# A change to a kernel

A Trainium2 kernel in raw Bass. Each change is traced through the code before it is run; then its result is given, and at the end why.

## The inputs

From the reference program:

~~~python
kernel_name = 'mk_flamingo_gated_d2_seqx_r8_370c61'
~~~

The reference program's inputs, by name, type and shape:

~~~text
x: float32 [64, 64, 128]
ctx_1024: float32 [64, 64, 128]
g_xattn: float32 [2]
g_ffn: float32 [2]
L0_xattn_wq_w: float32 [128, 128]
L0_xattn_wq_b: float32 [128]
L0_xattn_wk_w: float32 [128, 128]
L0_xattn_wk_b: float32 [128]
L0_xattn_wv_w: float32 [128, 128]
L0_xattn_wv_b: float32 [128]
L0_xattn_wo_w: float32 [128, 128]
L0_xattn_wo_b: float32 [128]
L0_ffn_Wg: float32 [128, 8]
L0_ffn_W1: float32 [8, 128, 256]
L0_ffn_W2: float32 [8, 128, 256]
L0_ffn_W3: float32 [8, 256, 128]
L1_xattn_w_sim: float32 [384]
L1_xattn_b_sim: float32 [1]
L1_xattn_W_qv: float32 [512, 128]
L1_xattn_b_qv: float32 [128]
L1_ffn_Wg: float32 [8, 128]
L1_ffn_bg: float32 [8]
L1_ffn_W1: float32 [8, 64, 128]
L1_ffn_W2: float32 [8, 128, 64]
~~~

## The kernel

This version passes the check below. Parts that the changes do not touch are left out, as marked.

~~~python
from contextlib import ExitStack
import numpy as np
import concourse.bass as bass
from concourse import mybir
F32 = mybir.dt.float32
BF16 = mybir.dt.bfloat16
F32R = mybir.dt.float32r
U32 = mybir.dt.uint32
ACT = mybir.ActivationFunctionType
ALU = mybir.AluOpType
AX = mybir.AxisListType.X
P = 128
D = 128
L = 64
NH = 16
DH = D // NH
NG = 4
HG = NH // NG
# ... lines 19 to 22 left out
TOKENS = 64 * L
# ... lines 24 to 28 left out
PACK = 10
# ... lines 30 to 37 left out
CH = TOKENS // P
UA = CH // 2
UH = UA // HALVES
UT = UH + 3
U4 = CH // 4
# ... lines 43 to 50 stand in the diff
    0, 128, 132, 134, 142, 144, 272, 288, 352, 354, 356, 358)
C_N = C_BD + 2 * NB
R_BO, R_BQV, R_BG = 0, 128, 256
R_N = 264
def constants():
# ... lines 56 to 58 left out
    c[p, C_KM + (p % 32) // DH] = 1
# ... lines 60 to 70 left out
    half = PACK // 2
# ... lines 72 to 74 left out
    far = np.zeros((2, P + 4 * P), np.float32)
# ... lines 76 to 81 left out
def flamingo(nc, x, ctx_tok, ctx_t, wq, wk, wv, wo, cols, rows, gates, consts, far,
             f0_wg, f0_w12, f0_w3, wqv, f1_wg, f1_w1, f1_w2, out):
    with ExitStack() as stack:
        def sb(name, shape, dt=F32):
            return stack.enter_context(nc.sbuf_tensor(name, shape, dt))
        def sem(name):
            return stack.enter_context(nc.semaphore(name))
        xs = sb("xs", [P, CH, D])
        ln = sb("ln", [P, CH, 2])
        cst = sb("cst", [P, C_N])
        colv = sb("colv", [P, 6])
        rowv = sb("rowv", [P, R_N])
        rsum = sb("rsum", [P, 2, D])
        rpart = sb("rpart", [P, 3, 2, D], BF16)
        rbias = sb("rbias", [P, 2, D], BF16)
        gate = sb("gate", [P, 5])
        tg = sb("tg", [P, 4])
        bvb = sb("bvb", [P, P])
        farf = sb("farf", [2, 5 * P])
        farb = sb("farb", [2, 5 * P], BF16)
        half = sb("half", [P, 4])
        stat = sb("stat", [P, 2, 4, 6])
        mv = sb("mv", [P, 2, 4, 2])
        ve = sb("ve", [P, 2, 4])
        wq_s, wk_s, wv_s, wo_s = (sb(n, [P, D]) for n in ("wq_s", "wk_s", "wv_s", "wo_s"))
        wv_eo = sb("wv_eo", [P, 2, D])
        bqs = sb("bqs", [P, 1])
        bkm = sb("bkm", [P, HG])
        xn = sb("xn", [P, 2, 4, D])
        cT = sb("cT", [P, 2, 4 * P])
        xT = sb("xT", [P, 2, 4 * P])
        QK = sb("QK", [P, U4, 4 * P])
        QT = QK[:, 0:U4 // 2, :].rearrange("p u (a t) -> p (u a) t", t=2 * P).rearrange("p (s g) t -> p s g t", s=2)
        Kb = QK[:, U4 // 2:U4, :].rearrange("p u (a t) -> p (u a) t", t=2 * P).rearrange("p (s g) t -> p s g t", s=2)
# ... lines 116 to 123 left out
        f0g_s = sb("f0g_s", [P, E])
# ... lines 125 to 209 left out
        def xc(u):
            return (xT[:, 0, :], xT[:, 1, :], PT[:, 2, :], PT[:, 3, :])[u % UG]
# ... lines 212 to 215 left out
        ident = cst[:, C_ID:C_ID + P]
        iota = cst[:, C_IO:C_IO + E]
        bank = [stack.enter_context(nc.psum_tensor(f"bank{i}", [P, 512], F32)) for i in range(8)]
# ... lines 219 to 226 stand in the diff
        zeroed = sem("zeroed")
# ... lines 228 to 235 stand in the diff
                names[name] = sem(name)
            return names[name]
        START_AT_ONE = {
# ... lines 239 to 245 stand in the diff
                eng.sem_inc(S(name), 1)
        block = stack.enter_context(nc.Block())
        x_v = x.rearrange("(t p) c -> p t c", p=P)
        out_v = out.rearrange("(t p) c -> p t c", p=P)
        ctx_v = ctx_tok.rearrange("(t p) c -> p t c", p=P)
# ... lines 251 to 257 stand in the diff
            with eng.Fori(0, turns) as i:
                for s in range(2):
                    body(i * 2 + (first + s), s, ahead)
            for u in range(first + 2 * turns, units):
# ... lines 262 to 267 stand in the diff
            with eng.Fori(0, (behind - loop) // 2) as i:
                for k in range(2):
                    it(i * 2 + (loop + k), (loop + k) % 2)
            for u in range(behind, end):
                it(u, u % 2)
        def wait(eng, semaphore, value):
            if not isinstance(value, int) or value > 0:
                eng.wait_ge(semaphore, value)
        def blocks(eng, step, first, last):
            with eng.Fori(0, last - first) as i:
                for q in range(TURN):
# ... lines 279 to 295 stand in the diff
            sp.dma_start(f1g_s[:], f1_wg).then_inc(ld_f1, 16)
            sp.dma_start(f1w1_s[:], f1_w1).then_inc(ld_f1, 16)
            sp.dma_start(f1w2_s[:], f1_w2).then_inc(ld_f1, 16)
            def half_sent(h):
                sp.wait_ge(zeroed, 16 * E * HALVES)
                sp.wait_ge(S("tails"), 16 * E * (h + 1))
                sp.wait_ge(S("table"), h + 1)
                for i in range(2):
                    sp.wait_ge(sent_s[i], 32 * UH * (h + 1))
            def first_of(t):
                return sp.value_load(table[0:1, 1, t:t + 1], min_val=0, max_val=HALVES * ROWS - P)
            def b_load(t, r):
                sp.dma_start(xb[:, t % 4, :], sent[bass.ds(r, P), :]).then_inc(ld_b[t % 4], 16)
            def c_tokens(u):
                sp.wait_ge(S("a_s"), NG * UA)
                sp.dma_start(QK[:, u, :].rearrange("p (c d) -> p c d", d=D), ctx_v[:, 4 * u:4 * u + 4, :]).then_inc(ld_cC, 16)
            def c_columns(u):
                sp.wait_ge(S("a_pt"), NG * UA)
                sp.dma_start(ctxT[:, u, :], ctx_t[:, 4 * P * u:4 * P * (u + 1)]).then_inc(ld_cC, 16)
            for u in range(UA - 2):
                sp.wait_ge(S("a_v"), u + 1)
                sp.dma_start(cT[:, u % 2, 0:2 * P], ctx_t[:, 2 * P * (u + 2):2 * P * (u + 3)]).then_inc(ld_cT[u % 2], 16)
                if u == 1:
                    sp.wait_ge(fill, 11)
                    for h in range(HALVES):
                        for e in range(E):
                            r = h * ROWS + E * REGION + P * e
                            sp.dma_start(sent[r:r + P, :], zero[:]).then_inc(zeroed, 16)
# ... lines 324 to 327 left out
            for t in range(4, NB):
# ... lines 329 to 331 left out
                sp.wait_ge(S("b_xt"), t - 3)
# ... lines 333 to 335 left out
                if 10 <= t < 10 + 4 * U4 and t % 4 == 2:
                    c_columns((t - 10) // 4)
                if 10 <= t < 10 + 4 * U4 and t % 4 == 0:
                    c_tokens((t - 10) // 4)
            with sp.Fori(0, U4, 1) as u:
                sp.wait_ge(S("d_x"), 1 + u * 4 + 4)
                sp.dma_start(out_v[:, bass.ds(u * 4, 4), :], xs[:, bass.ds(u * 4, 4), :]).then_inc(S("stored"), 16)
            sp.wait_ge(S("stored"), 16 * U4)
        @block.gpsimd
        def _(pool):
            start_at_one(pool, "gpsimd")
            for c, value in enumerate((EPS, 1.0, -0.5, float(np.e))):
                nc.gpsimd.memset(half[:, c:c + 1], value).then_inc(fill, 1)
            nc.gpsimd.memset(rbias[:], 0.0).then_inc(fill, 1)
            nc.gpsimd.memset(wv_eo[:], 0.0).then_inc(fill, 1)
            nc.gpsimd.memset(zero[:], 0.0).then_inc(fill, 1)
            nc.gpsimd.memset(onb[:], 1.0).then_inc(fill, 1)
# ... lines 353 to 359 stand in the diff
                h = k % 2
                nc.gpsimd.tensor_tensor(ve[:, h, 0:n], mv[:, h, 0:n, 1], half[:, 0:1].to_broadcast([P, n]), ALU.add).then_inc(S(f"ve{k // 3}"), 1)
                pool.wait_ge(S(f"ve{k // 3}"), stats_units[k] + u + 1)
                nc.gpsimd.tensor_copy(ln[:, bass.ds(u * n, n), 0], mv[:, h, 0:n, 0])
                nc.gpsimd.tensor_tensor(ln[:, bass.ds(u * n, n), 1], ve[:, h, 0:n], half[:, 2:3].to_broadcast([P, n]), ALU.pow).then_inc(S(f"ln{k}"), 1)
            def second_weight(k, u, n):
                pool.wait_ge(S("dif"), gated[k] + u + 1)
                nc.gpsimd.tensor_tensor(pe2[:, 0:n], half[:, 3:4].to_broadcast([P, n]), dif[:, 0:n], ALU.pow).then_inc(S("second"), 1)
            def send(u, s, behind=None):
                wait_alone(pool, S("r_row"), u + 1)
                rows = xr_end if isinstance(u, int) and u == UA - 1 else xr[:, s]
                for k in range(2):
                    for c in range(2):
                        if behind:
                            pool.wait_ge(S("b_xt"), behind[2 * k + c])
                        nc.gpsimd.indirect_dma_start(sent, bass.IndirectOffsetOnAxis(ap=rowu[:, s, 2 * k + c:2 * k + c + 1], axis=0),
                                                     rows[:, c, :], None).then_inc(sent_s[s], 16)
            def fetch(u, columns, *behind):
# ... lines 378 to 383 left out
                for i, j in enumerate(columns):
                    if u < UG:
                        pool.wait_ge(S("b_xt"), NBH + 5 + 35 * (8 * u + j) // 32)
                    else:
# ... lines 388 to 394 stand in the diff
                pool.wait_ge(S("w12_h"), e + 1)
                nc.gpsimd.tensor_tensor(f0w12_l[:, bass.ds(e, 1), :], f0w12_s[:, bass.ds(e, 1), :], f0w12_h[:, bass.ds(e, 1), :],
                                        ALU.subtract).then_inc(S("w12_l"), 1)
# ... lines 398 to 408 left out
            with pool.Fori(0, E // 2) as i:
# ... lines 410 to 440 left out
            def low_part(u):
                pool.wait_ge(S("d_xhs"), u + 1)
                nc.gpsimd.tensor_tensor(xTl[:, u % 2, :], xT[:, u % 2, :], xTh[:, u % 2, :], ALU.subtract).then_inc(S("d_xls"), 1)
# ... lines 444 to 478 left out
            for u in range(UG, U4):
                low_part(u)
                second_weight(3, u, 4)
                if u < U4 - 2:
                    rstd(3, u + 2, 4)
# ... lines 484 to 506 stand in the diff
            def a_pts(u, g):
                a.wait_ge(S("a_pt"), u * 4 + (g + 1))
                if g == 0:
                    a.wait_ge(S("a_pv"), 1 + u)
                nc.scalar.activation(PT[:, g, :], bank[6 + g % 2][:], ACT.Copy).then_inc(S("a_pts"), 1)
# ... lines 512 to 519 stand in the diff
            def it_a(u, s):
                if not isinstance(u, int):
                    a.wait_ge(ld_f0, 32)
                    nc.scalar.activation(f0w12_h[:, bass.ds(u - 3, 1), :], f0w12_s[:, bass.ds(u - 3, 1), :], ACT.Copy).then_inc(S("w12_h"), 1)
                if has(u):
                    a_pts(u, 0)
# ... lines 526 to 532 stand in the diff
                if has(u):
                    a_pts(u, 2)
                    a_pts(u, 3)
# ... lines 536 to 542 stand in the diff
                    a_exp(u + 1, 1 - s, 3)
            pipelined(a, it_a, -3, 3, UT, UA)
# ... lines 545 to 563 left out
            def c_xts(u):
                a.wait_ge(S("c_xt"), u + 1)
                wait(a, S("c_y"), u - 3)
                nc.scalar.activation(xc(u), bank[5][:], ACT.Copy).then_inc(S("c_xts"), 1)
            def c_e3(u):
                a.wait_ge(S("c_xt"), u + 1)
                nc.scalar.activation(e3[:], bank[5][:], ACT.Identity, bias=colv[:, W2S:W2S + 1],
                                     scale=colv[:, W3S:W3S + 1]).then_inc(S("c_e3"), 1)
            def c_exp(u, s):
                a.wait_ge(S("c_nmx"), u + 1)
                for k in range(4):
                    last = nc.scalar.activation(Pc[:, s, k, :], bank[S_BANK[u // UG]][:, P * k:P * (k + 1)], ACT.Exp,
                                                bias=nmx[:, k:k + 1], accum_out=sm[:, s, k:k + 1])
# ... lines 577 to 591 left out
            def d_xts(u):
                a.wait_ge(S("d_xt"), u + 1)
                nc.scalar.activation(xT[:, u % 2, :], bank[5][:], ACT.Copy).then_inc(S("d_xts"), 1)
# ... lines 595 to 614 left out
            for t in range(NB + 3):
# ... lines 616 to 624 left out
                if t == 8:
                    a.wait_ge(ld_f1, 48)
# ... lines 627 to 641 left out
            def d_gelu(u, k):
                a.wait_ge(S("d_h"), u * 4 + (k + 1))
                wait(a, S("d_hgg"), u * 4 + k)
                nc.scalar.activation(hg[:, k % 2, :], bank[(S_BANK[u // UG], 2)[k % 2]][:], ACT.Gelu).then_inc(S("d_gelu"), 1)
            def d_hts(u, k):
                a.wait_ge(S("d_ht"), 1 + u * 4 + (k + 1))
                wait(a, S("d_y"), u * 4 + k)
# ... lines 649 to 678 left out
        def _(v):
            start_at_one(v, "vector")
            def sums(k, u, n):
                wait_alone(v, S(f"mv{k}"), 1 + u * n)
                if k:
                    wait_alone(v, S(WRITTEN[k]), 1 + (u + 1) * WRITES[k])
                for c in range(n):
                    nc.vector.bn_stats(stat[:, k % 2, c, :], xs[:, u * n + c, :]).then_inc(S(f"bn{k // 3}"), 1)
            def moments(k, u, n):
                wait_alone(v, S(f"ln{k}"), 1 + u)
                wait_alone(v, S(f"bn{k // 3}"), CH * (k % 3) + u * n + n)
                for c in range(n):
                    nc.vector.bn_aggr(mv[:, k % 2, c, :], stat[:, k % 2, c, :]).then_inc(S(f"mv{k}"), 1)
# ... lines 692 to 694 left out
            def norm(u, n, dst, signal, k=0):
                if k:
                    v.wait_ge(S(f"ln{k}"), 2 + u)
                for c in range(n):
                    last = nc.vector.tensor_scalar(dst[:, c, :], xs[:, u * n + c, :], ln[:, u * n + c, 0:1],
                                                   ln[:, u * n + c, 1:2], ALU.subtract, ALU.mult)
                last.then_inc(S(signal), 1)
# ... lines 702 to 718 stand in the diff
                                             cst[:, C_VM:C_VM + 2].unsqueeze(1).unsqueeze(1).to_broadcast([P, 4, NH // 2, 2]))
            last.then_inc(prep, 1)
# ... lines 721 to 727 stand in the diff
            nc.vector.tensor_scalar(rowv[:, R_BO:R_BO + D], rowv[:, R_BO:R_BO + D], tg[:, 0:1], None, ALU.mult).then_inc(prep, 1)
            for e in range(2):
                last = nc.vector.tensor_copy(wv_eo[:, e, :].rearrange("p (h e d) -> p h e d", e=2, d=DH)[:, :, e, :],
                                             wv_s[:].rearrange("p (h e d) -> p h e d", e=2, d=DH)[:, :, e, :])
# ... lines 732 to 746 stand in the diff
            def a_vs(u, s):
                v.wait_ge(S("a_v"), u + 1)
# ... lines 749 to 755 left out
            def a_sub(u, s, g):
                v.wait_ge(S("a_max"), u * 4 + (g + 1))
                nc.vector.tensor_tensor(Pr[:, s, g, :].rearrange("p (m k) -> p m k", k=L), scores(g),
                                        mx[:, g, :].unsqueeze(2).to_broadcast([P, 8, L]), ALU.subtract).then_inc(S("a_sub"), 1)
# ... lines 760 to 762 left out
            def a_nrm(u):
                v.wait_ge(S("a_rec"), u + 1)
                o = bank[5][:, 0:NH * 18].rearrange("p (m c) -> p m c", c=18)
                nc.vector.tensor_tensor(att[:].rearrange("p (m e d) -> p m e d", e=2, d=DH),
                                        o[:, :, 0:16].rearrange("p m (e d) -> p m e d", e=2),
                                        rec[:].unsqueeze(3).to_broadcast([P, NH, 2, DH]), ALU.mult).then_inc(S("a_nrm"), 1)
            def a_x(u):
                v.wait_ge(S("a_y"), u + 1)
                xu = xs[:, bass.ds(u * 2, 2), :] if not isinstance(u, int) else xs[:, 2 * u:2 * u + 2, :]
                nc.vector.tensor_tensor(xu, bank[2][:, 2 * P:4 * P].rearrange("p (c d) -> p c d", d=D), xu, ALU.add).then_inc(S("a_x"), 1)
            def logits(k, u, n, scores):
                v.wait_ge(S("lgp"), gated[k] + u + 1)
                if k == 3:
                    nc.vector.tensor_tensor(lg[:, 0:n, :], scores, rowv[:, R_BG:R_BG + E].unsqueeze(1).to_broadcast([P, n, E]),
                                            ALU.add).then_inc(S("lgs"), 1)
# ... lines 778 to 783 left out
            def experts(k, u, n):
                v.wait_ge(S("top"), gated[k] * 2 + u * n + n)
                nc.vector.tensor_tensor(dif[:, 0:n], top[:, 0:n, 1], top[:, 0:n, 0], ALU.subtract).then_inc(S("dif"), 1)
# ... lines 787 to 791 left out
            def one_hot(k, u, n):
                v.wait_ge(S("idf"), gated[k] + u + 1)
                for h in range(2):
                    nc.vector.tensor_tensor(oh[:, h, 0:n, :], iota.unsqueeze(1).to_broadcast([P, n, E]),
                                            idf[:, 0:n, h:h + 1].to_broadcast([P, n, E]), ALU.is_equal).then_inc(S("oh"), 1)
            def denominator(k, u, n):
                v.wait_ge(S("second"), gated[k] + u + 1)
                nc.vector.tensor_scalar(den[:, 0:n], pe2[:, 0:n], 1.0, None, ALU.add).then_inc(S("den"), 1)
# ... lines 800 to 802 left out
            def first_weight(k, u, n, g, factor, w1):
                v.wait_ge(S("den"), gated[k] * 2 + u * 2 + 2)
                nc.vector.tensor_scalar(w1, den[:, 0:n], tg[:, g:g + 1], factor, ALU.mult, ALU.mult).then_inc(S("w"), 1)
            def second_weight(k, u, n, w1, w2):
                v.wait_ge(S("w"), gated[k] * 2 + u * 2 + 1)
                nc.vector.tensor_tensor(w2, w1, pe2[:, 0:n], ALU.mult).then_inc(S("w"), 1)
# ... lines 809 to 812 left out
            def r_mask(w):
                v.wait_ge(S("oh"), w * 2 + 2)
                nc.vector.tensor_tensor(chosen[:], oh[:, 0, 0:2, :], oh[:, 1, 0:2, :], ALU.add).then_inc(S("r_m"), 1)
            def r_pos(w):
# ... lines 817 to 820 left out
                nc.vector.tensor_tensor(pos[:], bank[3][:, RK:RK + 2 * E].rearrange("p (c e) -> p c e", e=E),
                                        run[:].unsqueeze(1).to_broadcast([P, 2, E]), ALU.add).then_inc(S("r_pos"), 1)
            def r_own(w):
                v.wait_ge(S("r_pos"), w + 1)
                nc.vector.tensor_tensor(ohp[:], oh[:, :, 0:2, :], pos[:].unsqueeze(1).to_broadcast([P, 2, 2, E]), ALU.mult).then_inc(S("r_ohp"), 1)
# ... lines 826 to 841 left out
            def t_count(h):
# ... lines 843 to 846 left out
                if h == 0:
                    v.wait_ge(S("tail"), 1)
                    nc.vector.tensor_copy(run[:], cst[:, C_RG + E:C_RG + 2 * E]).then_inc(S("r_new"), 1)
# ... lines 850 to 877 left out
            def t_first(h):
# ... lines 879 to 883 left out
                nc.vector.scalar_tensor_tensor(first_row[:, h:h + 1], ej[:], float(REGION), cn[:], ALU.mult, ALU.add).then_inc(S("t_col"), 1)
# ... lines 885 to 902 left out
            def back_shift(h):
                stepped()
                then(nc.vector.tensor_tensor(eqd[:], eqd[:], shift[:, h, :].unsqueeze(1).to_broadcast([P, 4 * UH, E]), ALU.mult))
            def back_row(h):
                stepped()
                then(nc.vector.tensor_reduce(bkf[:], eqd[:], AX, ALU.add))
                stepped()
                nc.vector.tensor_tensor(half_of(back, h), half_of(kept_row, h), bkf[:], ALU.add).then_inc(S("back"), 1)
            def kept_weight(w, k):
                return kept_w[:, bass.ds(w, 1), 2 * k:2 * k + 2].rearrange("p a c -> p (a c)")
            def it_a(u, s):
                if isinstance(u, int) and u == UT:
                    t_count(0)
                if isinstance(u, int) and u == UT + 1:
                    t_read(0)
                if has(u - 3):
                    r_pos(u - 3)
                    denominator(1, u - 3, 2)
                    r_own(u - 3)
# ... lines 922 to 934 stand in the diff
                if has(u - 2):
                    r_ln(u - 2, s)
# ... lines 937 to 940 left out
                if isinstance(u, int) and u == UT:
# ... lines 942 to 944 left out
                if isinstance(u, int) and u == UT:
# ... lines 946 to 948 left out
                if isinstance(u, int) and u == UT:
# ... lines 950 to 964 left out
                if isinstance(u, int) and u == UT:
# ... lines 966 to 977 left out
                    experts(1, u - 2, 2)
                if has(u - 1):
# ... lines 980 to 985 stand in the diff
                    r_mask(u - 2)
# ... lines 987 to 993 stand in the diff
                    v.wait_ge(S("b_xts"), t + 1)
                    nc.vector.tensor_tensor(xbl[:, k, :], bank[4][:, 0:P], xbh[:, k, :], ALU.subtract).then_inc(S("b_xls"), 1)
                if first >= 1 and last >= -1:
# ... lines 997 to 999 left out
                    nc.vector.tensor_tensor(act[:, 1 - k, :], sil[:, 1 - k, :], bank[1 - k][:, HID:2 * HID], ALU.mult).then_inc(S("b_act"), 1)
# ... lines 1001 to 1038 left out
            def c_nmx(u):
                v.wait_ge(S("c_rmx"), u + 1)
                nc.vector.tensor_scalar(nmx[:], rmx[:], -1.0, None, ALU.mult).then_inc(S("c_nmx"), 1)
                nc.vector.tensor_scalar(mcol[:], rmx[:], gate[:, 4:5], None, ALU.add).then_inc(S("c_mcol"), 1)
# ... lines 1043 to 1047 left out
            def c_bsub(u):
                v.wait_ge(S("c_bm"), u + 1)
                nc.vector.tensor_tensor(brow[:], maxima(u), bm[:].unsqueeze(2).to_broadcast([4, 2, L]), ALU.subtract).then_inc(S("c_bsub"), 1)
            def c_bs(u):
                v.wait_ge(S("c_bexp"), u + 1)
                nc.vector.tensor_reduce(bs[:], brow[:], AX, ALU.add).then_inc(S("c_bs"), 1)
# ... lines 1054 to 1056 left out
            def c_wrow(u):
                v.wait_ge(S("c_bs"), u * 2 + 2)
                nc.vector.tensor_tensor(wrow[:].rearrange("p (b l) -> p b l", l=L), brow[:],
                                        br[:].unsqueeze(2).to_broadcast([4, 2, L]), ALU.mult).then_inc(S("c_wrow"), 1)
            def c_wbd(u):
                v.wait_ge(S("c_wt"), u + 1)
                nc.vector.tensor_tensor(wbd[:], bank[OWN_BANK[u // UG]][:, 4:8].unsqueeze(2).to_broadcast([P, 4, 2]),
                                        cst[:, C_BI:C_BI + 2].unsqueeze(1).to_broadcast([P, 4, 2]), ALU.mult).then_inc(S("c_wbd"), 1)
# ... lines 1065 to 1067 left out
            def c_ehc(u, s):
                v.wait_ge(S("c_hcs"), u + 1)
                nc.vector.tensor_tensor(ehc[:, s, :].rearrange("p (b l) -> p b l", l=L),
                                        xc(u).rearrange("p (b l) -> p b l", l=L),
                                        hc[:].unsqueeze(2).to_broadcast([P, 8, L]), ALU.mult).then_inc(S("c_ehc"), 1)
# ... lines 1073 to 1335 left out
            for end in (UG, U4):
# ... lines 1337 to 1340 left out
                norm(first + 1, 4, xn[:, 1], "d_ln", 3)
# ... lines 1342 to 1350 left out
                    it_d(u, end)
        @block.tensor
# ... lines 1353 to 1360 stand in the diff
                last.then_inc(S(done), 1)
# ... lines 1362 to 1370 stand in the diff
                for b in range(4):
                    for e in range(2):
                        last = mm(bank[5][L * e:L * (e + 1), P * b:P * (b + 1)], cT[:, s, L * b:L * (b + 1)],
                                  wv_eo[:, e, :], start=True, stop=True)
                last.then_inc(S("a_v"), 1)
# ... lines 1376 to 1386 stand in the diff
                        t = P * p + L * b
                        last = mm(bank[g % 2][L * b:L * (b + 1), 256 * p:256 * (p + 1)], QT[:, s, g, t:t + L],
                                  Kb[:, s, :, t:t + L], start=True, stop=True)
                last.then_inc(S("a_s"), 1)
            def a_pt(u, s, g):
                pe.wait_ge(S("a_exp"), u * 4 + (g + 1))
                wait(pe, S("a_pts"), u * 4 + g)
                transposes("a_pt", bank[6 + g % 2], lambda c: Pr[:, s, g, P * c:P * (c + 1)], 4)
            def a_pv(u, s, g):
# ... lines 1396 to 1398 left out
                for p in range(2):
                    for h in range(2):
                        for b in range(2):
                            m = (p * 8 + 2 * g + h) * 18
                            c = P * (2 * p + h) + L * b
                            last = mm(bank[5][L * b:L * (b + 1), m:m + 18], PT[:, g, c:c + L],
# ... lines 1405 to 1420 left out
            def r_x(w, s):
                pe.wait_ge(S("r_ln"), w + 1)
                pe.wait_ge(S("r_run"), w + 1)
                rows = xr_end if isinstance(w, int) and w == UA - 1 else xr[:, s]
                transposes("r_xt", bank[3], lambda c: rows[:, c, :], 2)
            def r_lg(w):
                pe.wait_ge(S("r_xts"), w + 1)
                for c in range(2):
                    last = mm(bank[3][:, 2 * P + E * c:2 * P + E * (c + 1)], xT[:, 1, P * c:P * (c + 1)], f0g_s[:], start=True, stop=True)
                last.then_inc(S("lgp"), 1)
            def r_rank(w):
                pe.wait_ge(S("r_m"), w + 1)
                of = [bank[3][:, RK + E * c:RK + E * (c + 1)] for c in range(3)]
                mm(of[0], upb[:], chosen[:, 0, :], start=True, stop=True)
                mm(of[1], onb[:], chosen[:, 0, :], start=True, stop=False)
                mm(of[1], upb[:], chosen[:, 1, :], start=False, stop=True)
                mm(of[2], onb[:], chosen[:, 0, :], start=True, stop=False)
                mm(of[2], onb[:], chosen[:, 1, :], start=False, stop=True).then_inc(S("r_rank"), 1)
            def t_row(h):
                n = NW if h == 0 else NB - NW
                pe.wait_ge(S("t_col"), h + 1)
                mm(bank[3][0:1, TB:TB + NBH], first_row[:, h:h + 1], cst[:, C_ID + h * NBH:C_ID + (h + 1) * NBH], start=True, stop=True)
                for k in range(2):
# ... lines 1444 to 1457 stand in the diff
                    a_v(u, s)
                if has(u + 1):
# ... lines 1460 to 1466 stand in the diff
                if has(u - 2):
                    r_x(u - 2, s)
                if has(u):
# ... lines 1470 to 1477 stand in the diff
                    a_y(u - 1)
                if has(u - 2):
                    r_lg(u - 2)
                if has(u + 1):
                    a_s(u + 1, 1 - s, 3)
                if has(u):
                    a_pv(u, s, 0)
                    a_pv(u, s, 1)
                    a_pv(u, s, 2)
                    a_pv(u, s, 3)
                if isinstance(u, int) and u == UT:
                    pe.wait_ge(S("lgs"), u - 1)
                    t_row(0)
            pipelined(pe, it_a, -3, 3, UT, UA)
            pe.wait_ge(S("table"), 1)
            pe.wait_ge(ld_f0, 32)
# ... lines 1494 to 1505 left out
            def b_step(t):
# ... lines 1507 to 1513 left out
                if first >= 1 and last >= -1:
# ... lines 1515 to 1519 left out
                    mm(bank[1 - k][:], xbl[:, 1 - k, :], high, start=False, stop=True).then_inc(S("b_hg"), 1)
# ... lines 1521 to 1731 left out
def kernel(**inputs):
# ... lines 1733 to 1735 left out
    consts, far = constants()
# ... lines 1737 to 1766 left out
~~~

## The check

Each version is built for the chip and then run in the instruction-level simulator with its race detector on. The run must end, and the outputs must be finite and agree with the reference within bounds. A version can fail by a data race, a semaphore race, a deadlock, NaN or inf, wrong values, a read of memory that it has not written, or a refusal by the build. The simulator fills memory that was never written with NaN and refuses most reads of bytes that still belong to an earlier tile. The race detector takes semaphore waits and drains, with what follows from them, as order. Queue order serves between TensorE's matmuls and transposes, except in the row-tile case below; on another engine it does not order a compute instruction's write after an earlier compute instruction's read, whatever the distance. It also counts as data races, when nothing orders them, two engines on one PSUM bank and 32-partition quadrant, reads included; two matmuls from different row tiles of one tiling mode into one bank and quadrant; and two Pool instructions in which different Q7 cores both read or both write the same 16 partitions, the cores being counted from each operand's start partition. A wait on an engine's compute instruction covers its earlier compute instructions. Most reads of SBUF or PSUM bytes last written under another tensor's name are refused, padding included.

## Change 1, to the kernel above

~~~diff
--- before.py
+++ after.py
@@ -43,8 +43,8 @@
 UG = U4 // HALVES
 S_BANK, OWN_BANK = (7, 3), (3, 7)
 LG_FIRST = 2
-X_FIRST = (0, 4, 12, 20, CH)
-stats_units = {0: 0, 1: U4, 2: U4 + UA, 3: 0}
+X_FIRST = (0, 2, 4, 12, CH)
+stats_units = {0: 1, 1: U4 + 1, 2: U4 + UA + 1, 3: 0}
 gated = {1: 0, 3: UA}
 BQ, BK, BV, W1S, W2S, W3S = range(6)
 C_ID, C_KM, C_VM, C_IO, C_BI, C_UP, C_RG, C_TR, C_P, C_RW, C_MK, C_BD = (
@@ -219,8 +219,8 @@
         sent = nc.dram_tensor("sent", (HALVES * ROWS, D), F32, kind="Internal").ap()
         done = [nc.dram_tensor(f"done{h}", (NBH * P, D), F32, kind="Internal").ap() for h in range(HALVES)]
         ld_x = [sem(f"ld_x{i}") for i in range(4)]
-        ld_small, ld_attn, ld_f0g, ld_f0, ld_c, ld_f1 = (
-            sem(n) for n in ("ld_small", "ld_attn", "ld_f0g", "ld_f0", "ld_c", "ld_f1"))
+        ld_first, ld_small, ld_attn, ld_f0, ld_c, ld_f1 = (
+            sem(n) for n in ("ld_first", "ld_small", "ld_attn", "ld_f0", "ld_c", "ld_f1"))
         ld_cT = [sem(f"ld_cT{i}") for i in range(2)]
         ld_cC = sem("ld_cC")
         sent_s = [sem(f"sent{i}") for i in range(2)]
@@ -228,8 +228,7 @@
         ld_b = [sem(f"ld_b{i}") for i in range(4)]
         st_b = [sem(f"st_b{i}") for i in range(4)]
         back_s = [sem(f"back{i}") for i in range(3)]
-        fill, prep, prep_pe, prep_act, prep_b0 = (
-            sem(n) for n in ("fill", "prep", "prep_pe", "prep_act", "prep_b0"))
+        fill, prep, prep_pe, prep_act = (sem(n) for n in ("fill", "prep", "prep_pe", "prep_act"))
         names = {}
         def S(name):
             if name not in names:
@@ -239,7 +238,7 @@
             "vector": ("a_x", "a_nrm", "c_x", "c_sum", "d_hgg", "d_x", "mv0", "mv1", "mv2", "mv3"),
             "scalar": ("a_pts", "d_gelu", "d_hts"),
             "tensor": ("a_pv", "d_ht", "d_y"),
-            "gpsimd": ("ln0", "ln1", "ln2", "ln3"),
+            "gpsimd": ("ln1", "ln2", "ln3"),
         }
         def start_at_one(eng, which):
             for name in START_AT_ONE[which]:
@@ -251,7 +250,7 @@
         def wait_alone(eng, semaphore, value):
             if not isinstance(value, int):
                 eng.compute_val(value)
-            eng.wait_ge(ld_small, 80)
+            eng.wait_ge(ld_small, 64)
             eng.wait_ge(semaphore, value)
         def skewed(eng, units, first, ahead, body):
             turns = (units - first - ahead) // 2
@@ -262,6 +261,8 @@
                 body(u, (u - first) % 2, units - 1 - u)
         def has(u, units=UA):
             return not isinstance(u, int) or 0 <= u < units
+        def begun(u):
+            return isinstance(u, int) and u <= -2
         def pipelined(eng, it, first, loop, behind, end):
             for u in range(first, loop):
                 it(u, u % 2)
@@ -279,17 +280,22 @@
                     step(i * TURN + (TURN * first + q), q, TURN, 4)
         @block.sync
         def _(sp):
-            sp.dma_start(xs[:, 0:4, :], x_v[:, 0:4, :]).then_inc(ld_x[0], 16)
-            sp.dma_start(cst[:], consts).then_inc(ld_small, 16)
-            sp.dma_start(colv[:], cols).then_inc(ld_small, 16)
-            sp.dma_start(rowv[:], rows.partition_broadcast(P)).then_inc(ld_small, 16)
-            sp.dma_start(gate[:], gates.partition_broadcast(P)).then_inc(ld_small, 16)
-            sp.dma_start(farf[:], far).then_inc(ld_small, 16)
-            for s in range(2):
-                sp.dma_start(cT[:, s, 0:2 * P], ctx_t[:, 2 * P * s:2 * P * (s + 1)]).then_inc(ld_cT[s], 16)
-            for i in range(1, 4):
+            def x_load(i):
                 some = slice(X_FIRST[i], X_FIRST[i + 1])
                 sp.dma_start(xs[:, some, :], x_v[:, some, :]).then_inc(ld_x[i], 16)
+            def first_columns(s):
+                sp.dma_start(cT[:, s, 0:2 * P], ctx_t[:, 2 * P * s:2 * P * (s + 1)]).then_inc(ld_cT[s], 16)
+            x_load(0)
+            sp.dma_start(cst[:], consts).then_inc(ld_first, 16)
+            first_columns(0)
+            x_load(1)
+            first_columns(1)
+            sp.dma_start(gate[:], gates.partition_broadcast(P)).then_inc(ld_small, 16)
+            x_load(2)
+            sp.dma_start(rowv[:], rows.partition_broadcast(P)).then_inc(ld_small, 16)
+            sp.dma_start(farf[:], far).then_inc(ld_small, 16)
+            sp.dma_start(f0g_s[:], f0_wg).then_inc(ld_small, 16)
+            x_load(3)
             sp.dma_start(f0w12_s[:], f0_w12).then_inc(ld_f0, 16)
             sp.dma_start(f0w3_s[:], f0_w3).then_inc(ld_f0, 16)
             sp.dma_start(wqv_s[:], wqv).then_inc(ld_c, 16)
@@ -353,7 +359,6 @@
             nc.gpsimd.memset(chosen[:], 0.0).then_inc(fill, 1)
             nc.gpsimd.memset(QK[:, 0:U4 // 2, :], 0.0).then_inc(fill, 1)
             nc.gpsimd.memset(w1c[:], 0.0).then_inc(fill, 1)
-            pool.dma_start(f0g_s[:], f0_wg).then_inc(ld_f0g, 16)
             pool.wait_ge(fill, 11)
             def rstd(k, u, n):
                 pool.wait_ge(S(f"mv{k}"), 1 + u * n + n)
@@ -388,7 +393,13 @@
                         pool.wait_ge(S(behind[i][0]), behind[i][1])
                     nc.gpsimd.indirect_dma_start(yg[:, s, j, :], None, done[u // (U4 // HALVES)],
                                                  bass.IndirectOffsetOnAxis(ap=gidx[:, s, j:j + 1], axis=0)).then_inc(back_s[s], 16)
-            with pool.Fori(0, U4) as u:
+            for i in range(2):
+                two = slice(2 * i, 2 * i + 2)
+                pool.wait_ge(S("mv0"), 1 + 2 * i + 2)
+                nc.gpsimd.tensor_tensor(ve[:, 0, two], mv[:, 0, two, 1], half[:, 0:1].to_broadcast([P, 2]), ALU.add).then_inc(S("ve0"), 1)
+                pool.wait_ge(S("ve0"), i + 1)
+                nc.gpsimd.tensor_tensor(ln[:, two, 1], ve[:, 0, two], half[:, 2:3].to_broadcast([P, 2]), ALU.pow).then_inc(S("ln0"), 1)
+            with pool.Fori(1, U4) as u:
                 rstd(0, u, 4)
             rstd(1, 0, 2)
             def w12_low(e):
@@ -484,23 +495,36 @@
         @block.scalar
         def _(a):
             start_at_one(a, "scalar")
-            for w_s, w in ((wq_s, wq), (wk_s, wk), (wv_s, wv), (wo_s, wo)):
-                a.dma_start(w_s[:], w).then_inc(ld_attn, 16)
-            a.wait_ge(ld_small, 80)
-            nc.scalar.activation(tg[:], gate[:, 0:4], ACT.Tanh).then_inc(prep_act, 1)
+            a.dma_start(colv[:], cols).then_inc(ld_first, 16)
+            for w_s, w, signal in ((wk_s, wk, ld_first), (wq_s, wq, ld_first), (wv_s, wv, ld_attn), (wo_s, wo, ld_attn)):
+                a.dma_start(w_s[:], w).then_inc(signal, 16)
+            a.wait_ge(ld_first, 64)
             nc.scalar.activation(bqs[:], colv[:, BQ:BQ + 1], ACT.Copy, scale=float(DH) ** -0.5).then_inc(prep_act, 1)
             def a_xts(u):
                 a.wait_ge(S("a_xt"), u + 1)
                 nc.scalar.activation(xT[:, 0, 0:2 * P], bank[4][:, 0:2 * P], ACT.Copy).then_inc(S("a_xts"), 1)
+            def a_qs(s, g):
+                rows_g = slice(32 * g, 32 * (g + 1))
+                return nc.scalar.activation(QT[rows_g, s, g, :], bank[4][rows_g, 0:2 * P], ACT.Identity, bias=bqs[rows_g], scale=float(DH) ** -0.5)
+            def a_ks(s, keys):
+                for j in range(HG):
+                    last = nc.scalar.activation(Kb[:, s, j, :], keys, ACT.Identity,
+                                                bias=bkm[:, j:j + 1], scale=cst[:, C_KM + j:C_KM + j + 1])
+                return last
             def a_qks(u, s):
                 a.wait_ge(S("a_qk"), u + 1)
                 for g in range(NG):
-                    rows_g = slice(32 * g, 32 * (g + 1))
-                    nc.scalar.activation(QT[rows_g, s, g, :], bank[4][rows_g, 0:2 * P], ACT.Identity, bias=bqs[rows_g], scale=float(DH) ** -0.5)
-                for j in range(HG):
-                    last = nc.scalar.activation(Kb[:, s, j, :], bank[4][:, 2 * P:4 * P], ACT.Identity,
-                                                bias=bkm[:, j:j + 1], scale=cst[:, C_KM + j:C_KM + j + 1])
-                last.then_inc(S("a_qks"), 1)
+                    a_qs(s, g)
+                a_ks(s, bank[4][:, 2 * P:4 * P]).then_inc(S("a_qks"), 1)
+            def first_keys():
+                a.wait_ge(prep_pe, 1)
+                a.wait_ge(prep, 1)
+                a_ks(0, bank[7][:, 0:2 * P])
+            def first_queries():
+                a.wait_ge(S("a_qk"), 1)
+                a.wait_ge(fill, 11)
+                for g in range(NG):
+                    a_qs(0, g).then_inc(prep_act, 1)
             def a_exp(u, s, g):
                 a.wait_ge(S("a_sub"), u * 4 + (g + 1))
                 nc.scalar.activation(Pr[:, s, g, :], Pr[:, s, g, :], ACT.Exp).then_inc(S("a_exp"), 1)
@@ -512,8 +536,11 @@
             def a_ats(u):
                 a.wait_ge(S("a_at"), u + 1)
                 nc.scalar.activation(attT[:], bank[2][:, 0:2 * P], ACT.Copy).then_inc(S("a_ats"), 1)
-            a.wait_ge(prep, 3)
-            a.wait_ge(fill, 11)
+            first_keys()
+            a_xts(0)
+            first_queries()
+            a.wait_ge(ld_small, 64)
+            nc.scalar.activation(tg[:], gate[:, 0:4], ACT.Tanh).then_inc(prep_act, 1)
             def r_xts(v):
                 a.wait_ge(S("r_xt"), v + 1)
                 nc.scalar.activation(xT[:, 1, 0:2 * P], bank[3][:, 0:2 * P], ACT.Copy).then_inc(S("r_xts"), 1)
@@ -526,7 +553,7 @@
                     a_pts(u, 1)
                 if has(u - 1):
                     a_ats(u - 1)
-                if has(u + 2):
+                if has(u + 2) and not begun(u):
                     a_xts(u + 2)
                 if has(u - 2):
                     r_xts(u - 2)
@@ -536,7 +563,7 @@
                 if has(u + 1):
                     a_exp(u + 1, 1 - s, 0)
                     a_exp(u + 1, 1 - s, 1)
-                if has(u + 2):
+                if has(u + 2) and not begun(u):
                     a_qks(u + 2, s)
                 if has(u + 1):
                     a_exp(u + 1, 1 - s, 2)
@@ -702,17 +729,28 @@
             def first_stats(u):
                 v.wait_ge(ld_x[sum(4 * u >= t for t in X_FIRST[1:])], 16)
                 stats(0, u, 4)
-            def first_group():
-                v.wait_ge(ld_x[0], 16)
-                for c in range(4):
+            def first_tiles(i):
+                v.wait_ge(ld_x[i], 16)
+                for c in range(2 * i, 2 * i + 2):
                     nc.vector.bn_stats(stat[:, 0, c, :], xs[:, c, :]).then_inc(S("bn0"), 1)
-                v.wait_ge(S("bn0"), 4)
-                for c in range(4):
+                v.wait_ge(S("bn0"), 2 * i + 2)
+                for c in range(2 * i, 2 * i + 2):
                     nc.vector.bn_aggr(mv[:, 0, c, :], stat[:, 0, c, :]).then_inc(S("mv0"), 1)
-            first_group()
-            v.wait_ge(ld_small, 80)
-            v.wait_ge(prep_act, 2)
+            def first_norm(i):
+                v.wait_ge(S("mv0"), 1 + 2 * i + 2)
+                v.wait_ge(S("ln0"), i + 1)
+                for c in range(2):
+                    t = 2 * i + c
+                    last = nc.vector.tensor_scalar(xn[:, i, c, :], xs[:, t, :], mv[:, 0, t, 0:1], ln[:, t, 1:2], ALU.subtract, ALU.mult)
+                last.then_inc(S("a_ln"), 1)
+            first_tiles(0)
+            v.wait_ge(ld_first, 64)
             nc.vector.tensor_scalar(bkm[:], cst[:, C_KM:C_KM + HG], colv[:, BK:BK + 1], None, ALU.mult).then_inc(prep, 1)
+            first_tiles(1)
+            first_norm(0)
+            first_norm(1)
+            v.wait_ge(ld_small, 64)
+            v.wait_ge(prep_act, NG + 2)
             nc.vector.tensor_scalar(rsum[:, 1, :], rowv[:, R_BQV:R_BQV + D], tg[:, 1:2], None, ALU.mult).then_inc(prep, 1)
             for s in range(2):
                 last = nc.vector.tensor_copy(Vb[:, s, :, :, 16:18],
@@ -721,7 +759,7 @@
             nc.vector.tensor_copy(farb[:], farf[:]).then_inc(prep, 1)
             nc.vector.tensor_copy(upb[:], cst[:, C_UP:C_UP + P]).then_inc(S("r_prep"), 1)
             nc.vector.tensor_copy(run[:], cst[:, C_RG:C_RG + E]).then_inc(S("r_run"), 1)
-            v.wait_ge(ld_attn, 64)
+            v.wait_ge(ld_attn, 32)
             v.wait_ge(fill, 11)
             nc.vector.tensor_copy(bvb[:], colv[:, BV:BV + 1].to_broadcast([P, P]))
             nc.vector.tensor_scalar(wo_s[:], wo_s[:], tg[:, 0:1], None, ALU.mult).then_inc(prep, 1)
@@ -732,15 +770,15 @@
             last.then_inc(prep, 1)
             nc.vector.tensor_copy(w1c[:].rearrange("p c m -> p (c m)")[:, 0:16:5], colv[:, W1S:W1S + 1].to_broadcast([P, 4])).then_inc(prep, 1)
             def split_biases():
-                v.wait_ge(prep_pe, 1)
-                nc.vector.tensor_tensor(rsum[:, 0, :], bank[7][:, 0:D], rowv[:, R_BO:R_BO + D], ALU.add).then_inc(prep_b0, 1)
-                v.wait_ge(prep_b0, 1)
+                v.wait_ge(prep_pe, 2)
+                nc.vector.tensor_tensor(rsum[:, 0, :], bank[7][:, 0:D], rowv[:, R_BO:R_BO + D], ALU.add).then_inc(S("rpart"), 1)
+                v.wait_ge(S("rpart"), 1)
                 for k in range(3):
                     nc.vector.tensor_copy(rpart[:, k], rsum[:]).then_inc(S("rpart"), 1)
-                    v.wait_ge(S("rpart"), 2 * k + 1)
+                    v.wait_ge(S("rpart"), 2 * k + 2)
                     if k < 2:
                         nc.vector.tensor_tensor(rsum[:], rsum[:], rpart[:, k], ALU.subtract).then_inc(S("rpart"), 1)
-                        v.wait_ge(S("rpart"), 2 * k + 2)
+                        v.wait_ge(S("rpart"), 2 * k + 3)
                 for k in range(3):
                     last = nc.vector.tensor_copy(rbias[32 * k:32 * k + 1], rpart[32 * k:32 * k + 1, k])
                 last.then_inc(S("rbias"), 1)
@@ -922,13 +960,11 @@
                     r_sum(u - 3)
                     inverse(1, u - 3, 2)
                     r_keep(u - 3, 1 - s)
-                if has(u + 3):
+                if has(u + 3) and not begun(u):
                     wait(v, S("a_xt"), u + 2)
                     if isinstance(u, int):
                         v.wait_ge(S("ln0"), 2 + (u + 3) // 2)
                     norm(u + 3, 2, xn[:, 1 - s], "a_ln")
-                if isinstance(u, int) and u == -3:
-                    split_biases()
                 if isinstance(u, int) and -2 <= u < 2:
                     for group in ((1,), (2, 3), (4, 5), (6, 7))[u + 2]:
                         first_stats(group)
@@ -980,6 +1016,8 @@
                     moments(1, u - 1, 2)
                 if has(u + 1):
                     a_sub(u + 1, 1 - s, 3)
+                if isinstance(u, int) and u == -1:
+                    split_biases()
                 if has(u - 2):
                     as_float(1, u - 2, 2)
                     one_hot(1, u - 2, 2)
@@ -987,7 +1025,8 @@
                 if has(u):
                     a_rec(u)
                     a_nrm(u)
-            pipelined(v, it_a, -3, 3, UT, UA)
+            for u in range(-3, UA):
+                it_a(u, u % 2)
             def b_step(t, q, first, last):
                 k = q % 2
                 if last >= 0:
@@ -1353,8 +1392,6 @@
         def _(pe):
             start_at_one(pe, "tensor")
             mm = nc.tensor.matmul
-            pe.wait_ge(prep, 7)
-            mm(bank[7][:, 0:D], bvb[:], wo_s[:], start=True, stop=True).then_inc(prep_pe, 1)
             def transposes(done, dst, src, n):
                 for c in range(n):
                     last = nc.tensor.transpose(dst[:, P * c:P * (c + 1)], src(c), ident)
@@ -1362,9 +1399,19 @@
             def unread(b, n):
                 for _ in range(n):
                     mm(bank[b][:], onb[:], rbias[:, 1:2, :].to_broadcast([P, 4, D]), start=True, stop=True)
+            def output_bias():
+                pe.wait_ge(prep, 7)
+                mm(bank[7][:, 0:D], bvb[:], wo_s[:], start=True, stop=True).then_inc(prep_pe, 1)
+            def a_k(s, keys):
+                return mm(keys, wk_s[:], cT[:, s, 0:2 * P], start=True, stop=True)
+            def a_q():
+                return mm(bank[4][:, 0:2 * P], wq_s[:], xT[:, 0, 0:2 * P], start=True, stop=True)
             def a_xt(u, s):
                 pe.wait_ge(S("a_ln"), u + 1)
-                wait(pe, S("a_qks"), u)
+                if isinstance(u, int) and u == 1:
+                    pe.wait_ge(prep_act, NG + 1)
+                else:
+                    wait(pe, S("a_qks"), u - 1)
                 transposes("a_xt", bank[4], lambda c: xn[:, s, c, :], 2)
             def a_v(u, s):
                 pe.wait_ge(S("a_nrm"), 1 + u)
@@ -1376,11 +1423,13 @@
             def a_qk(u, s):
                 pe.wait_ge(S("a_xts"), u + 1)
                 pe.wait_ge(ld_cT[s], (u - s) * 8 + 16)
-                mm(bank[4][:, 0:2 * P], wq_s[:], xT[:, 0, 0:2 * P], start=True, stop=True)
-                mm(bank[4][:, 2 * P:4 * P], wk_s[:], cT[:, s, 0:2 * P], start=True, stop=True).then_inc(S("a_qk"), 1)
+                a_q()
+                a_k(s, bank[4][:, 2 * P:4 * P]).then_inc(S("a_qk"), 1)
             def a_s(u, s, g):
-                if g == 0:
-                    pe.wait_ge(S("a_qks"), u + 1)
+                if isinstance(u, int) and u == 0:
+                    pe.wait_ge(prep_act, g + 2)
+                elif g == 0:
+                    pe.wait_ge(S("a_qks"), u)
                 wait(pe, S("a_sub"), u * 4 + (g - 1))
                 for p in range(2):
                     for b in range(2):
@@ -1444,14 +1493,28 @@
                     w = C_BD + k * NB + h * NW
                     last = mm(bank[3][0:1, TB + NBH + n * k:TB + NBH + n * (k + 1)], en[:, h:h + 1], cst[:, w:w + n], start=True, stop=True)
                 last.then_inc(S("t_row"), 1)
-            pe.wait_ge(S("r_prep"), 1)
-            pe.wait_ge(ld_f0g, 16)
+            pe.wait_ge(fill, 8)
+            unread(6, 8)
+            pe.wait_ge(ld_first, 64)
+            pe.wait_ge(ld_cT[0], 16)
+            a_k(0, bank[7][:, 0:2 * P]).then_inc(prep_pe, 1)
+            unread(6, 2)
+            a_xt(0, 0)
+            unread(6, 2)
+            pe.wait_ge(S("a_xts"), 1)
+            a_q().then_inc(S("a_qk"), 1)
+            unread(6, 3)
             def it_a(u, s):
                 if has(u):
                     a_pt(u, s, 0)
                     a_pt(u, s, 1)
                 if isinstance(u, int) and u == UT + 1:
                     pe.wait_ge(S("table"), 1)
+                if isinstance(u, int) and u == 0:
+                    pe.wait_ge(prep, 7)
+                if isinstance(u, int) and u == 2:
+                    pe.wait_ge(S("r_prep"), 1)
+                    pe.wait_ge(ld_small, 64)
                 if has(u - 3):
                     r_rank(u - 3)
                 if has(u):
@@ -1460,7 +1523,7 @@
                     a_s(u + 1, 1 - s, 0)
                 if has(u - 1):
                     a_at(u - 1)
-                if has(u + 2):
+                if has(u + 2) and not begun(u):
                     a_xt(u + 2, s)
                 if has(u + 1):
                     a_s(u + 1, 1 - s, 1)
@@ -1470,8 +1533,10 @@
                     a_pt(u, s, 2)
                 if has(u + 1):
                     a_s(u + 1, 1 - s, 2)
-                if has(u + 2):
+                if has(u + 2) and not begun(u):
                     a_qk(u + 2, s)
+                if isinstance(u, int) and u == -1:
+                    output_bias()
                 if has(u):
                     a_pt(u, s, 3)
                 if has(u - 1):
~~~

### Trace

1. The diff, hunk by hunk.
   - Constants: `X_FIRST` becomes (0, 2, 4, 12, CH); `stats_units` for k=0,1,2 rises by one.
   - Semaphores: `ld_first` arrives, `ld_f0g` and `prep_b0` go, `ln0` no longer starts at one, and `wait_alone` uses 64.
   - `begun(u)` is added for u <= -2.
   - SP: loads are reordered, with f0g on `ld_small`.
   - Pool: its f0g load goes; two half-group rstd steps precede `Fori(1, U4)`.
   - Scalar: `colv`, wk and wq go on `ld_first`, wv and wo on `ld_attn`; `a_qs`, `a_ks`, `first_keys` (bank 7) and `first_queries` (bank 4) are added, and tanh moves later. Units 0 and 1 are partly skipped in `it_a`.
   - Vector: `first_tiles` and `first_norm` are added; `split_biases` moves from u=-3 to u=-1, after `a_sub(0, ., 3)`, with `rpart` renumbered. The Fori becomes a Python loop.
   - PE: the bank 7 bias matmul becomes `output_bias` at u=-1. A unit 0 prologue uses banks 7, 4 and 6, and the waits on `a_qks` shift by one.

2. Load counts. `ld_small` gets gate, rowv, farf and f0g: 4*16 = 64. `ld_first` gets cst, colv, wk and wq: 64. `ld_attn` gets 32. All are full sums, so each wait means every load has landed. `first_stats(1)` starts at tile 4: 4>=2 and 4>=4 give `ld_x[2]`, tiles 4 to 11. Group 3 starts at tile 12 and takes `ld_x[3]`. These agree.

3. Statistics counts. Pool increments `ve0` twice for group 0. `rstd(0, 1, 4)` waits for 1+1+1 = 3, its own increment. Group 7 gives 9 = U4+1, and `rstd(1, 0, 2)` waits for U4+2. `ln0` goes 0, 1, 2 for group 0, the value it formerly had from the initial one. The last norm waits for 2 + 15//2 = 9, and the total is 2+7 = 9. The two half-group steps do not write `ln[..., 0]` of tiles 0 to 3, but `first_norm` takes the mean from `mv`. Does a later `bn_aggr` overwrite `mv[:, 0]` unordered with that read? Its wait for `bn0` 8 needs bn_stats instructions issued after `first_norm`, and a wait on these covers the earlier read.

4. PE prologue. `fill` 8 is the memset of `onb`, after `rbias` at 5, so `unread(6, 8)` reads written bytes. `a_k(0)` follows `ld_first` 64 and `ld_cT[0]` 16, writes bank 7 and sets `prep_pe` to 1. `first_keys` needs that and `prep` 1 (bkm), which Vector issues before any wait on Scalar beyond the loads. `a_xt(0,0)` needs `a_ln` 1 from `first_norm(0)`; `a_xts(0)` follows; `a_q` sets `a_qk` to 1. Vector waits for `prep_act` 6 only after both norms. The total is bqs 1, queries 4, tanh 1 = 6. No cycle. Kb occupies the second half of QK and the memset only the first; `fill` 11 guards the queries.

5. Units 0 and 1. `a_s(0, ., g)` waits for `prep_act` g+2: bqs plus queries 0 to g, with the keys issued before them on Scalar. `a_xt(1)` waits for 5, so all bank 4 query reads are done. `a_qks(1)` is now the first increment; `a_s(1)` waits for 1 and `a_xt(2)` for 1. The shift is consistent. `norm(2)` at u=-1, s=1 writes `xn[:, 0]` after `a_xt` 1, matching PE.

6. `output_bias` at u=-1 waits for `prep` 7: bkm, rsum, Vb, farb, wo, rowv, wv_eo make seven, with bvb earlier on the queue. Its write into bank 7 comes after `first_keys` read it, because PE has already passed `prep_act` 2 in `a_s(0, ., 0)`. It sets `prep_pe` to 2. `rpart` counts run 1; 2, 3; 4, 5; 6, against waits 1; 2, 3; 4, 5; 6. These close.

7. Who next writes bank 7, and is the Vector read in `split_biases` finished by then? The reader is `tensor_tensor(rsum[:, 0, :], bank[7][:, 0:D], ...)`, issued on Vector after `a_sub(u + 1, 1 - s, 3)` at u=-1, so after `a_sub` of unit 0, group 3. The next writer is `a_pt(0, s, 1)`: `bank[6 + g % 2]` with g=1 is bank 7, all 128 partitions, columns 0 to 511. PE's `it_a(0)` begins with `a_pt(u, s, 0)` and `a_pt(u, s, 1)`.

8. The waits before that writer are `a_exp` >= 2 and `a_pts` >= 1. `a_pts` starts at one, so the second passes at once. `a_exp` 2 comes from Scalar's `a_exp(0, ., 1)`, which waits for `a_sub` 2. Earlier on PE, `a_s(0, ., 3)` waits for `a_sub` 0*4+(3-1) = 2; `a_xt(1)` waits for `a_ln` 2, and `output_bias` for `prep` 7. Each names a Vector instruction before the `split_biases` read. Scalar's `a_xts(1)` and `a_exp(0)` steps do not wait for `rpart` or `rbias` either.

9. Could group 3 itself force the order? Group 3 makes Vector wait for PE's `a_s(0, ., 3)`, which holds the reader back, not the writer. PE goes from `a_s(0, ., 3)` to `a_pt(0, ., 0)` and `a_pt(0, ., 1)` with only `a_exp` 2 needed. The extra wait for `prep` 7 at u=0 comes after these two, and already holds. In the old order the read was at u=-3, before all `a_sub` instructions, so `a_exp` 2 covered it.

10. The overlap is plain. PE transposes into bank 7 columns 0 to 127 while Vector may be reading them, and Scalar's `a_pts(0, 1)` reads the same bank. The Trainium skill's PSUM page says that two engines on one bank and quadrant at once collide, and its overview page that VectorE and TensorE are independent processors needing a semaphore between them. Nothing printed gives one. If the write wins, the bias would also be wrong.

11. Remaining places: the Vector Python loop still meets the `u == UT` and `UT + 1` branches, and `has` bounds the units. PE's `r_prep` and `ld_small` waits at u=2 precede the first `r_x`.

12. Forecast: counts and loads agree and no cycle appears. The moved `split_biases` read of bank 7 is unordered with the transpose of unit 0, group 1, and the race detector should report it before any value is compared. The left-out Vector lines could not help, since the missing wait is on PE or Scalar.

Verdict before the run: it fails with a data race (chance of passing: 5 in 100).

### Result

The version failed with a data race.

~~~text
PsumBankConflict: PSUM bank conflict (core 0): DVE READ(bank7) and the earlier PE WRITE(bank7) both use PSUM bank 7, partitions 0-31, and nothing orders them: the earlier instruction is PE instruction #48 and engine DVE is only synchronized with PE instructions through #40.
Prior Instruction I-7290 :  PE Matmult out=[dt.float32@bank7_set+384:[[512, 128], [1, 128]]] in=[dt.float32@cst_set:[[518, 128], [1, 128]], dt.float32@Pr_set+896:[[4096, 128], [1, 128]]] start_tensor_calc=True stop_tensor_calc=True is_transpose=True tile_size=(128, 128) tile_position=(0, 0)  update:S[a_pt]++1
Current Instruction I-4065 : DVE TensorTensor wait:S[prep_pe]>=2 out=[dt.float32@rsum_set:[[256, 128], [1, 128]]] in=[dt.float32@bank7_set:[[512, 128], [1, 128]], dt.float32@rowv_set:[[264, 128], [1, 128]]] op=AluOpType.add  update:S[rpart]++1
~~~

## Trying a fix

Steps 7 to 10 already found this fault. The PE write is the last transpose of `a_pt(0, 0, 1)` (`bank7_set+384`, `Pr_set+896`, #48). The DVE read is `split_biases`, whose `prep_pe` 2 reaches only #40. PE must wait for `rpart` 1 before writing.

~~~diff
--- before.py
+++ after.py
@@ -1508,4 +1508,6 @@
                 if has(u):
                     a_pt(u, s, 0)
+                    if isinstance(u, int) and u == 0:
+                        pe.wait_ge(S("rpart"), 1)
                     a_pt(u, s, 1)
                 if isinstance(u, int) and u == UT + 1:
~~~

The first `rpart` increment belongs to the read itself, so the wait orders all bank 7 writes of unit 0 after it. Later increments follow Vector's own wait for 1. A cycle is unlikely: the read needs `output_bias` and `a_s(0, ., 3)`, both earlier on PE. The Scalar reads of bank 7 follow `a_pt`. A second fault in the long prologue, which this one hid, remains the main risk. Chance of passing: 83 in 100.

The patched version passed the check.

The pass confirms that with PE's wait for `rpart` 1 the detector finds no unordered pair; the patched version was not run on a chip. The wait cures the fault: it holds the bank 7 transposes of group 1, and the PE work queued behind them, until the read is done.

"`prep_pe` 2 reaches only #40" is false: by the printed PE lines `prep_pe` 2 is #36, and #40, the end of `a_s(0, ., 3)`, is reached through Vector's wait for `a_s` 4. "PE must wait" is too strong: Scalar could wait before `a_exp(0, ., 1)`. "All bank 7 writes of unit 0" is false too: `a_k(0, ...)` writes it before the read. "The Scalar reads of bank 7 follow `a_pt`" holds for `a_pts` but not for `first_keys`, which reads the product of `a_k(0, ...)` before any `a_pt`; `prep_act` 2 orders that read before `output_bias`.

## Why change 1 failed

The deciding rule, two engines on one PSUM bank and quadrant with nothing to order them, is in the check and on the Trainium skill's PSUM page. By that page an overlap on a chip raises `PSUM_COLLISION` and corrupts reads; a completed transpose also replaces the bias product. Before the change the read stood at u=-3, ahead of all `a_sub` instructions, so `a_exp` 2 covered it. Chip not run.

The trace in hindsight. Steps 7 to 9 decided it: they named the reader and the next writer, and showed how far back the writer's waits reach. By the message's order the transpose had already been made when DVE read.

One detail of step 1 is false: under Scalar it says that units 0 and 1 are partly skipped in `it_a`. `begun(u)` holds only for u <= -2, so `has(u + 2) and not begun(u)` skips unit 0 alone there and on PE; Vector's `has(u + 3) and not begun(u)` skips the norms of both units. Step 5 reads unit 1 correctly, and the forecast does not rest on the slip.

The recount agrees for `prep` 7, `prep_act` 6, `ve0` 9, `ln0` 9 and `rpart` 1 to 6. The patched version keeps the load reordering, the shifted `a_qks` waits and the `ln0` counts, so those closings in steps 2 to 6 stand under the check. Step 12 mentions left-out Vector lines but does not rest on them.

To carry over. When a read of a shared PSUM bank moves later on its engine, find the next access to that bank and quadrant by another engine, and recount whether the waits before it, with what follows from them, still reach a compute instruction or an explicit drain of the reading engine at or after the read's new place.
